# A change to a kernel

A Trainium2 kernel in raw Bass. Each change is traced through the code before it is run; then its result is given, and at the end why.

## The inputs

From the reference program:

~~~python
kernel_name = 'mk_decoder_postln_d1_seqx_r8_a140e9'
~~~

The reference program's inputs, by name, type and shape:

~~~text
x: float32 [32, 100, 128]
ctx_1024: float32 [32, 1444, 128]
L0_attn_W_r: float32 [128, 128]
L0_attn_b_r: float32 [128]
L0_attn_W_k: float32 [128, 128]
L0_attn_b_k: float32 [128]
L0_attn_W_v: float32 [128, 128]
L0_attn_b_v: float32 [128]
L0_attn_W_g: float32 [128, 128]
L0_attn_b_g: float32 [128]
L0_attn_W_o: float32 [128, 128]
L0_attn_b_o: float32 [128]
L0_attn_decay: float32 [16, 1, 1]
L0_attn_eta: float32 [16, 1, 1]
L0_attn_time_mix_r: float32 [1, 1, 128]
L0_attn_time_mix_k: float32 [1, 1, 128]
L0_attn_time_mix_v: float32 [1, 1, 128]
L0_attn_time_mix_g: float32 [1, 1, 128]
L0_attn_gn_weight: float32 [128]
L0_attn_gn_bias: float32 [128]
L0_xattn_Wq: float32 [128, 128]
L0_xattn_bq: float32 [128]
L0_xattn_Wk: float32 [128, 128]
L0_xattn_bk: float32 [128]
L0_xattn_Wv: float32 [128, 128]
L0_xattn_bv: float32 [128]
L0_xattn_Wo: float32 [128, 128]
L0_xattn_bo: float32 [128]
L0_ffn_gate_w: float32 [8, 128]
L0_ffn_gate_b: float32 [8]
L0_ffn_w1: float32 [8, 128, 128]
L0_ffn_b1: float32 [8, 128]
L0_ffn_w2: float32 [8, 128, 128]
L0_ffn_b2: float32 [8, 128]
L0_ffn_w3: float32 [8, 128, 128]
L0_ffn_b3: float32 [8, 128]
~~~

## The kernel

This version passes the check below. Parts that the changes do not touch are left out, as marked.

~~~python
from contextlib import ExitStack
import concourse.bass as bass
from concourse import mybir
F32 = mybir.dt.float32
BF16 = mybir.dt.bfloat16
I32 = mybir.dt.int32
U32 = mybir.dt.uint32
ALU = mybir.AluOpType
ACT = mybir.ActivationFunctionType
AX = mybir.AxisListType
RMAX = bass.bass_isa.ReduceOp.max
B, T, C = 32, 100, 128
H, D = 16, 8
S = 1444
E, TOPK = 8, 2
G = 4
NG = B // G
GT = G * T
Q4 = 4
NQ = H // Q4
# ... lines 21 to 26 stand in the diff
ROWS = SLOTS * 16
UNITS = 2
UC = 4 * 2 * T
KC = (482, 482, 480)
NU = KT * UNITS
SS = 3
# ... lines 33 to 39 left out
def rows_of(t):
    return LAST if t == KT - 1 else 128
def build(nc, xT, xn, ctxT, Wrkvg, brkvg, mix, WoT, vec_c, bias_t, dec_in, eta_in,
          Wq, Wk, Wv, Wxo, gate_wT, gate_b, dec_all_in, headsel_in, w1, w2, w3, b12, b3, ident_in, iota_in, out):
    with ExitStack() as ctx:
        def sb(name, shape, dt=F32):
            return ctx.enter_context(nc.sbuf_tensor(name, shape, dt))
        def sem(name):
            return ctx.enter_context(nc.semaphore(name))
        rkv_d = nc.dram_tensor("rkv_d", (B, T, 3 * C), F32).ap()
        wkv_d = nc.dram_tensor("wkv_d", (B, T, C), F32).ap()
        qparts_d = nc.dram_tensor("qparts_d", (3, C, B * T), BF16).ap()
        kparts_d = nc.dram_tensor("kparts_d", (2, 3, C, S), BF16).ap()
        ident = sb("ident", [128, 128])
# ... lines 54 to 60 left out
        wo_s = sb("wo_s", [C, C])
        vecc = sb("vecc", [C, 4])
        bias_s = sb("bias_s", [T, 4, C])
        dec = sb("dec", [128, Q4])
        root_eta = sb("root_eta", [T, 2 * H])
        wq_s = sb("wq_s", [C, C])
        wk_s = sb("wk_s", [C, C])
        wv_s = sb("wv_s", [C, C])
# ... lines 69 to 72 left out
        x1 = sb("x1", [T, B + 1, C])
        dec_all = sb("dec_all", [1, 2, H])
        clip_test = sb("clip_test", [1, 4, H])
        flags = sb("flags", [1, 4], I32)
        headsel = sb("headsel", [C, H])
        qabs = sb("qabs", [C, B + 1])
# ... lines 79 to 86 stand in the diff
            return v
        at = [0]
# ... lines 89 to 137 stand in the diff
        b3_s = view(carve(C), C, rows=E)
        x2, fin, pr, cw = ([view(carve(G * k), G * k, rows=T).rearrange("p (b n) -> p b n", b=G) for _ in range(2)]
                           for k in (C, C, E, E))
        x2T, h1, h2 = ([view(carve(GT), GT) for _ in range(2)] for _ in range(3))
# ... lines 142 to 145 left out
        ps = ctx.enter_context(nc.psum_tensor("ps", [128, 8, 512], F32))
# ... lines 147 to 152 left out
        proj_done = sem("proj_done")
        bias_done = sem("bias_done")
        sig_done = sem("sig_done")
        gated = sem("gated")
# ... lines 157 to 160 left out
        rkv_out = [sem(f"rkv_out{i}") for i in range(2)]
        rkv_in = sem("rkv_in")
        chain = sem("chain")
# ... lines 164 to 168 left out
        clip_sig = sem("clip_sig")
        clip_flag = sem("clip_flag")
        wkv_ready = sem("wkv_ready")
        wkv_out = sem("wkv_out")
# ... lines 173 to 184 stand in the diff
        kst_in = [sem(f"kst_in{i}") for i in range(2)]
        chore_posted = sem("chore_posted")
        chore_taken = sem("chore_taken")
        score1 = sem("score1")
        score1_read = sem("score1_read")
        rmax_ready = sem("rmax_ready")
        amax_ready = sem("amax_ready")
        scored = sem("scored")
# ... lines 193 to 198 stand in the diff
        flag_ready = sem("flag_ready")
        y_ready = sem("y_ready")
        x2_ready = sem("x2_ready")
        x2T_posted = sem("x2T_posted")
# ... lines 203 to 216 left out
        out_stored = [sem(f"out_stored{i}") for i in range(2)]
# ... lines 218 to 225 left out
        def passed(eng):
            eng.sem_inc(waits_passed, 1)
        def chained(eng, sm, base):
            n = [0]
            def link(ins):
                n[0] += 1
                ins.then_inc(sm, 1)
                eng.wait_ge(sm, base + n[0])
            return link, n
        N_STEP = 13
        @block.sync
# ... lines 237 to 242 stand in the diff
            load_x(0)
            load_x(1)
            for dst, src in ((b_rkvg, brkvg), (ident, ident_in), (iota, iota_in), (wo_s, WoT), (vecc, vec_c), (bias_s, bias_t), (dec, dec_in),
                             (root_eta, eta_in), (wq_s, Wq), (wk_s, Wk), (wv_s, Wv), (wxo_s, Wxo), (gw_s, gate_wT),
                             (gb_s, gate_b), (dec_all, dec_all_in), (headsel, headsel_in)):
                sp.dma_start(dst[:], src).then_inc(consts_in, 16)
            def redistribute(g):
                sp.wait_ge(rkv_out[g % 2], 16 * (g // 2) + 32)
                for q in range(NQ):
# ... lines 252 to 257 stand in the diff
                if g + 3 < NG:
                    sp.wait_ge(proj_done, g + 1 + 2)
                    load_x(g + 3)
                sp.wait_ge(rkv_ready, g + 1)
                sp.dma_start(rkv_d[g * G:(g + 1) * G].rearrange("b t n -> t b n"),
                             rkv_nat[g % 2][:, :, :]).then_inc(rkv_out[g % 2], 16)
# ... lines 264 to 297 stand in the diff
                    passed(sp)
                    sp.dma_start(kparts_d[u, :, :, o:o + w].rearrange("s c n -> c s n"), kpart[:, :, o:o + w]
                                 ).then_inc(kpart_out, 16)
                    o += w
                sp.wait_ge(kpart_out, 16 * 3 * (b + 1))
                passed(sp)
# ... lines 304 to 313 stand in the diff
                    passed(sp)
# ... lines 315 to 321 stand in the diff
            around(B - 2, 0, 0, B - 1)
            around(B - 1, 1, None, 0)
            sp.wait_ge(kst_in[0], 16 * 3 * SLOTS * (B // 2 + 1))
            sp.wait_ge(y_ready, B)
            for dst, src in zip(wexp, (w1, w2, w3)):
                sp.dma_start(dst[:, :, :], src.rearrange("e d o -> d e o")).then_inc(experts_in, 16)
            sp.dma_start(b12_s[:, :, :], b12).then_inc(experts_in, 16)
            sp.dma_start(b3_s[:, :], b3).then_inc(experts_in, 16)
            with sp.Fori(0, NG // 2) as gg:
                for u in range(2):
                    g = gg * 2 + u
                    sp.wait_ge(out_ready, g + 1)
                    passed(sp)
                    sp.dma_start(out[bass.ds(g * G, G)].rearrange("b t n -> t b n"), fin[u][:, :, :]
                                 ).then_inc(out_stored[u], 16)
            for u in range(2):
# ... lines 338 to 343 stand in the diff
                    g = gg * 2 + u
                    pe.wait_ge(xg_in[u], 16 * (gg + 1))
                    pe.wait_ge(bias_done, g + 1)
                    for b in range(G):
                        o = ps[0:T, 4 * u + b, :]
# ... lines 349 to 382 stand in the diff
                for s in range(2):
                    for e in range(2):
                        last = nc.tensor.transpose(ps[0:T, 7, s * 256 + e * 112:s * 256 + e * 112 + 128],
                                                   acc_s[:, s * 200 + e * 100:s * 200 + e * 100 + 100], ident[:])
# ... lines 387 to 428 left out
            def attention(b, u):
# ... lines 430 to 453 left out
                with pe.Else():
                    pe.sem_inc(score1, NU)
                    for n in range(NU):
                        pe.wait_ge(exp_done, NU * (b + 1) + n - SS + 1)
                        scores(u, n).then_inc(scored, 1)
                        if n < 2:
                            pv_unit(b - 1, 1 - u, NU - 2 + n)
                        else:
                            pv_unit(b, u, n - 2)
# ... lines 463 to 481 stand in the diff
            for n in (NU - 2, NU - 1):
                pv_unit(B - 1, 1, n)
            for name in ("sums", "attn", "out"):
                i = CHORE[name] - CHORE["sums"]
                if i == 0:
                    pe.wait_ge(acc_copied, B + 1)
                pe.wait_ge(chore_taken, PRO + NCH * B + i)
# ... lines 489 to 557 left out
        def _(act):
# ... lines 559 to 582 left out
            with act.Else():
                def minus_v(t, u):
                    nc.scalar.activation(prod[u][:, :, :, D], rkv[:, bass.ds(t, 1), 64:96].rearrange(
                        "p o (h d) -> p (o h) d", d=D), ACT.Copy, scale=-1.0).then_inc(act_recur, 1)
                act.wait_ge(recur, 1)
                minus_v(0, 0)
                with act.Fori(0, T // 2) as i:
                    for u in range(2):
                        t = 2 * i + u
                        act.wait_ge(recur, t * STEPS + 1)
                        for h in range(Q4):
                            last = nc.scalar.activation(decayed[:, 64 * h:64 * h + 64],
                                                        state[u][:, 64 * h:64 * h + 64], ACT.Copy,
                                                        scale=dec[:, h:h + 1])
                        last.then_inc(act_recur, 1)
                        minus_v(t + 1, 1 - u)
# ... lines 599 to 608 stand in the diff
                flag = act.value_load(flags[0:1, 1 + u:2 + u], min_val=0, max_val=1)
                with act.If(flag):
                    for n in range(NU):
                        m = rows_of(n // 2)
                        act.wait_ge(dif_ready, NU * b + n + 1)
                        act.wait_ge(pv_done, NU * b + n + 1)
                        nc.scalar.activation(pexp[n % SS][0:m, :], dif[n % 2][0:m, :], ACT.Exp,
                                             scale=float(D) ** -0.5).then_inc(exp_done, 1)
                with act.Else():
                    for n in range(NU):
                        m = rows_of(n // 2)
                        act.wait_ge(pv_done, NU * b + n + 1)
                        act.wait_ge(scored, NU * b + n + 1)
                        nc.scalar.activation(pexp[n % SS][0:m, :].rearrange("p (a n) -> p a n", a=2),
                                             ps[0:m, 2 * (n % SS):2 * (n % SS) + 2, 0:400], ACT.Exp,
                                             scale=float(D) ** -0.5).then_inc(exp_done, 1)
# ... lines 625 to 633 left out
            def relus(g, u, last):
                for e in range(E + 1):
                    if e < E:
                        act.wait_ge(h1_posted, g * E + e + 1)
                        nc.scalar.activation(h1[e % 2][:, :], ps[:, 2 + e % 2, 0:GT], ACT.Relu,
                                             bias=b12_s[:, 0, e:e + 1]).then_inc(h1_ready, 1)
                    if e >= 1:
                        act.wait_ge(h2_posted, g * E + e)
                        act.wait_ge(h3_posted, g * E + e - 2 + 2)
                        nc.scalar.activation(h2[(e - 1) % 2][:, :], ps[:, 4 + (e - 1) % 2, 0:GT], ACT.Relu,
                                             bias=b12_s[:, 1, e - 1:e]).then_inc(h2_ready, 1)
# ... lines 645 to 654 left out
            with act.Fori(0, NG // 2 - 1) as gg:
                relus(gg * 2, 0, False)
                relus(gg * 2 + 1, 1, False)
            relus(NG - 2, 0, False)
# ... lines 659 to 664 stand in the diff
                pool.sem_inc(rprod_ready, 1)
            with pool.Else():
                with pool.Fori(0, T // 2) as i:
                    for u in range(2):
                        t = 2 * i + u
                        pool.wait_ge(recur, (t + 1) * STEPS + 1)
                        nc.gpsimd.tensor_tensor(
                            rprod.rearrange("p (h i j) -> p h i j", h=4, i=D),
                            state[1 - u].rearrange("p (h i j) -> p h i j", h=4, i=D),
                            rkv[:, bass.ds(t, 1), 0:32].rearrange("p o (h d) -> p (o h) d", d=D).unsqueeze(
                                2).broadcast_to([128, 4, D, D]), ALU.mult).then_inc(rprod_ready, 1)
            def maxima(b, u):
# ... lines 677 to 679 left out
                with pool.If(flag):
                    pool.wait_ge(rmax_ready, b + 1)
                    passed(pool)
                    nc.gpsimd.partition_all_reduce(amax[:, :], rmax[:, :], 128, RMAX).then_inc(amax_ready, 1)
                with pool.Else():
                    pool.sem_inc(amax_ready, 1)
            with pool.Fori(0, B // 2) as i:
                maxima(2 * i, 0)
                maxima(2 * i + 1, 1)
# ... lines 689 to 697 stand in the diff
            dve.sem_inc(exp_done, NU)
            link, n = chained(dve, chain, 0)
            for u in range(2):
                link(V.memset(xg[u][:, :, 0:1], 0.0))
            dve.sem_inc(xg_zero, 1)
# ... lines 703 to 715 left out
            n_pre = n[0]
            n_a = 3
# ... lines 718 to 755 left out
            link(V.tensor_tensor(clip_test[:, 2, :], clip_test[:, 2, :], clip_test[:, 0, :], ALU.mult))
            link(V.tensor_tensor(clip_test[:, 1, :], clip_test[:, 1, :], he, ALU.mult))
            link(V.scalar_tensor_tensor(clip_test[:, 3, :], clip_test[:, 2, :], 28.0, clip_test[:, 1, :], ALU.mult,
# ... lines 759 to 766 stand in the diff
                return v.unsqueeze(2).broadcast_to([128, 4, D, D])
            def over_j(v):
                return v.unsqueeze(3).broadcast_to([128, 4, D, D])
# ... lines 770 to 775 left out
            dve.sem_inc(recur, 1)
# ... lines 777 to 832 left out
            last.then_inc(var_ready, 1)
            dve.wait_ge(std_ready, 1)
            link(V.reciprocal(small[:, 84:88], small[:, 80:84]))
            for h in range(4):
                w = wkv[:, 1:T + 1, 8 * h:8 * h + 8]
                last = V.tensor_scalar(w, w, small[:, 64 + 2 * h:65 + 2 * h], small[:, 84 + h:85 + h],
# ... lines 839 to 920 stand in the diff
                dve.wait_ge(chain, base + 1)
                if not isinstance(b, int):
                    dve.wait_ge(amax_ready, b)
                V.tensor_scalar(flags[0:1, 1 + u:2 + u], clip_test[0:1, 0, 0:1], SCORE_BOUND * float(D) ** 0.5,
# ... lines 925 to 941 stand in the diff
            def take_sums(posted, base):
                link, n = chained(dve, chain, base)
                dve.wait_ge(chore_posted, posted)
# ... lines 945 to 949 left out
                V.tensor_tensor(attn[:, :, :], attn[:, :, :], bias_s[:, 1, :].rearrange("p (h d) -> p h d", d=D),
                                ALU.add).then_inc(chore_taken, 1)
            def take_attn(posted):
                dve.wait_ge(chore_posted, posted)
                V.tensor_copy(attnT[:, :], ps[:, 7, 0:T]).then_inc(chore_taken, 1)
            def take_out(b, posted):
                dve.wait_ge(chore_posted, posted)
                xb = x1[:, bass.ds(b, 1), :].rearrange("p o n -> p (o n)")
                V.tensor_tensor(xb, ps[0:T, 7, 0:C], xb, ALU.add).then_inc(chore_taken, 1)
            n_b = 3 * n_k + 1 + n_bound + n_sums
            def chore(b, u, name, base):
# ... lines 961 to 966 stand in the diff
                    take_v(b + 1, 1 - u, int(name[1]), posted)
                elif name == "sums":
                    take_sums(posted, base + 3 * n_k + 1 + n_bound)
# ... lines 970 to 973 left out
            def attention(b, u, base):
# ... lines 975 to 978 left out
                with dve.If(flag):
                    for n in range(NU):
                        un, m = n % 2, rows_of(n // 2)
                        dve.wait_ge(score1, NU * b + n + 1)
                        src = ps[0:m, 2 * (n % SS):2 * (n % SS) + 2, 0:400]
                        dst = rmax[0:m, un * UC:(un + 1) * UC].rearrange("p (a n) -> p a n", a=2)
# ... lines 985 to 992 left out
                    for n in range(NU):
                        un, m = n % 2, rows_of(n // 2)
                        dve.wait_ge(scored, NU * b + n + 1)
                        dve.wait_ge(exp_done, NU * (b + 1) + n - 1)
                        V.tensor_tensor(dif[un][0:m, :].rearrange("p (a n) -> p a n", a=2),
                                        ps[0:m, 2 * (n % SS):2 * (n % SS) + 2, 0:400],
                                        amax[0:m, un * UC:(un + 1) * UC].rearrange("p (a n) -> p a n", a=2),
                                        ALU.subtract).then_inc(dif_ready, 1)
# ... lines 1001 to 1003 left out
                with dve.Else():
                    dve.sem_inc(score1_read, NU)
                    dve.sem_inc(rmax_ready, 1)
# ... lines 1007 to 1019 stand in the diff
            base2 += B * n_b
            copy_sums(B)
            take_sums(PRO + NCH * B + 1, base2)
            take_attn(PRO + NCH * B + 2)
            take_out(B, PRO + NCH * B + 3)
            dve.wait_ge(chore_taken, PRO + NCH * B + 3)
            dve.sem_inc(y_ready, B)
# ... lines 1027 to 1043 left out
            def prepare(link, g, u, part, done):
                def src(b):
# ... lines 1046 to 1126 left out
def kernel(**inputs):
# ... lines 1128 to 1131 left out
    A, X, F = "L0_attn_", "L0_xattn_", "L0_ffn_"
# ... lines 1133 to 1167 left out
~~~

## The check

Each version is built for the chip and then run in the instruction-level simulator with its race detector on. The run must end, and the outputs must be finite and agree with the reference within bounds. A version can fail by a data race, a semaphore race, a deadlock, NaN or inf, wrong values, a read of memory that it has not written, or a refusal by the build. The simulator fills memory that was never written with NaN and refuses most reads of bytes that still belong to an earlier tile.

## Change 1, to the kernel above

~~~diff
--- before.py
+++ after.py
@@ -21,6 +21,7 @@
 KT = (S + 127) // 128
 LAST = S - (KT - 1) * 128
 PAIRS = H // 2
+ARENA = 38800
 SLOTS = 6
 K_PART = (0, 0, 0, 1, 1, 2)
 Q_PART = (0, 1, 2, 0, 1, 0)
@@ -79,8 +80,8 @@
         kabs = sb("kabs", [C, 4])
         kbound = sb("kbound", [C, 1])
         gate = sb("gate", [T, B, C])
-        arena = sb("arena", [128, 39000])
-        def view(off, n, shape=None, dt=F32, rows=128, **dims):
+        arena = sb("arena", [128, ARENA])
+        def view(off, n, dt=F32, rows=128):
             v = arena[0:rows, off:off + n]
             if dt != F32:
                 v = v.bitcast(dt)
@@ -89,49 +90,61 @@
         def carve(n):
             o = at[0]
             at[0] += n
-            assert at[0] <= 39000, at[0]
+            assert at[0] <= ARENA, at[0]
             return o
-        xg = [view(carve(G * (T + 1)), G * (T + 1)).rearrange("p (b t) -> p b t", b=G) for _ in range(2)]
-        nat = [view(carve(G * 512), G * 512, rows=T).rearrange("p (b n) -> p b n", b=G) for _ in range(2)]
-        rkv_nat = [view(carve(G * 3 * C), G * 3 * C, rows=T).rearrange("p (b n) -> p b n", b=G) for _ in range(2)]
-        gsig = view(carve(G * C), G * C, rows=T).rearrange("p (b n) -> p b n", b=G)
+        def per_batch(v):
+            return v.rearrange("p (b n) -> p b n", b=G)
         rkv = view(carve((T + 1) * 96), (T + 1) * 96).rearrange("p (t n) -> p t n", n=96)
+        over_wkv = at[0]
         wkv = view(carve((T + 1) * 32), (T + 1) * 32).rearrange("p (t n) -> p t n", n=32)
-        kv_sq = view(carve(G * 2 * C), G * 2 * C, rows=T).rearrange("p (b n) -> p b n", b=G)
-        nrm = view(carve(G * 2 * H), G * 2 * H, rows=T).rearrange("p (b n) -> p b n", b=G)
         state = [view(carve(256), 256) for _ in range(2)]
         decayed = view(carve(256), 256)
         prod = [view(carve(288), 288).rearrange("p (h i j) -> p h i j", h=4, i=D) for _ in range(2)]
         upd = view(carve(256), 256)
         rprod = view(carve(256), 256)
         small = view(carve(128), 128)
-        s1_end = at[0]
-        at[0] = 0
-        natw = [view(carve(GT * 0 + G * C), G * C, rows=T).rearrange("p (b n) -> p b n", b=G) for _ in range(2)]
-        xin = [view(carve(G * C), G * C, rows=T).rearrange("p (b n) -> p b n", b=G) for _ in range(2)]
-        attT = view(carve(GT), GT)
-        osum = view(carve(G * C), G * C, rows=T).rearrange("p (b n) -> p b n", b=G)
-        x1T = view(carve(GT), GT)
-        qres = view(carve(GT), GT)
-        qpart = view(carve(3 * GT // 2), 3 * GT // 2, dt=BF16).rearrange("p (s n) -> p s n", s=3)
-        bst = view(carve(64), 64)
-        at[0] = 0
-        ctx_s = [view(carve(S), S) for _ in range(2)]
+        stage2 = at[0]
+        at[0] = over_wkv
+        xg = [per_batch(view(carve(G * (T + 1)), G * (T + 1))) for _ in range(2)]
+        gsig = per_batch(view(carve(G * C), G * C, rows=T))
+        kv_sq = per_batch(view(carve(G * 2 * C), G * 2 * C, rows=T))
+        nrm = per_batch(view(carve(G * 2 * H), G * 2 * H, rows=T))
+        assert at[0] <= over_wkv + (T + 1) * 32
+        at[0] = stage2
+        kst0 = carve(PAIRS * S // 2)
         kres = view(carve(KC[0]), KC[0])
         kpart = view(carve(3 * S // 2), 3 * S // 2, dt=BF16).rearrange("p (s n) -> p s n", s=3)
-        kst = [view(carve(PAIRS * S // 2), PAIRS * S // 2, dt=BF16, rows=ROWS).rearrange("p (h n) -> p h n", h=PAIRS)
-               for _ in range(2)]
+        over_k = at[0]
+        ctx_s = [view(carve(S), S) for _ in range(2)]
         qst = [view(carve(PAIRS * T), PAIRS * T, dt=BF16, rows=ROWS).rearrange(
             "p (h e t) -> p h e t", h=PAIRS, e=2) for _ in range(2)]
         vst = [view(carve(KT * 256), KT * 256).rearrange("p (k h n) -> p k h n", k=KT, h=PAIRS) for _ in range(2)]
         pexp = [view(carve(UC), UC) for _ in range(SS)]
-        dif = [view(carve(UC), UC) for _ in range(2)]
-        rmax = view(carve(2 * UC), 2 * UC)
-        amax = view(carve(2 * UC), 2 * UC)
         acc_s = view(carve(4 * T), 4 * T)
         rden = view(carve(H), H, rows=T)
         attn = view(carve(C), C, rows=T).rearrange("p (h d) -> p h d", h=H)
         attnT = view(carve(T), T)
+        at[0] = kst0
+        rkv_nat = [per_batch(view(carve(G * 3 * C), G * 3 * C, rows=T)) for _ in range(2)]
+        nat = [per_batch(view(carve(G * 512), G * 512, rows=T)) for _ in range(2)]
+        assert at[0] <= over_k
+        at[0] = 0
+        natw = [per_batch(view(carve(G * C), G * C, rows=T)) for _ in range(2)]
+        xin = [per_batch(view(carve(G * C), G * C, rows=T)) for _ in range(2)]
+        osum = [per_batch(view(carve(G * C), G * C, rows=T)) for _ in range(2)]
+        attT = [view(carve(GT), GT) for _ in range(2)]
+        x1T = [view(carve(GT), GT) for _ in range(2)]
+        qpart = [view(carve(3 * GT // 2), 3 * GT // 2, dt=BF16).rearrange("p (s n) -> p s n", s=3) for _ in range(2)]
+        qres = view(carve(GT), GT)
+        bst = view(carve(64), 64)
+        assert at[0] <= over_wkv
+        at[0] = 0
+        kst = [view(o, PAIRS * S // 2, dt=BF16, rows=ROWS).rearrange("p (h n) -> p h n", h=PAIRS)
+               for o in (kst0, carve(PAIRS * S // 2))]
+        dif = [view(carve(UC), UC) for _ in range(2)]
+        rmax = view(carve(2 * UC), 2 * UC)
+        amax = view(carve(2 * UC), 2 * UC)
+        assert at[0] <= stage2
         at[0] = 0
         wexp = [view(carve(E * C), E * C).rearrange("p (e n) -> p e n", e=E) for _ in range(3)]
         b12_s = view(carve(2 * E), 2 * E).rearrange("p (l e) -> p l e", l=2)
@@ -173,12 +186,17 @@
         var_ready = sem("var_ready")
         std_ready = sem("std_ready")
         natw_in = [sem(f"natw_in{i}") for i in range(2)]
-        natw_used = sem("natw_used")
-        xin_used = sem("xin_used")
-        pe_c = sem("pe_c")
-        dve_c = sem("dve_c")
+        wkvT_posted = sem("wkvT_posted")
+        attT_ready = sem("attT_ready")
+        o_posted = sem("o_posted")
+        x_added = sem("x_added")
+        x1_ready = sem("x1_ready")
+        x1T_posted = sem("x1T_posted")
+        x1T_ready = sem("x1T_ready")
+        q_posted = sem("q_posted")
+        q_high = sem("q_high")
         qpart_ready = sem("qpart_ready")
-        q_out = sem("q_out")
+        q_out = [sem(f"q_out{i}") for i in range(2)]
         ctx_in = [sem(f"ctx_in{i}") for i in range(2)]
         kpart_ready = sem("kpart_ready")
         kpart_out = sem("kpart_out")
@@ -193,6 +211,7 @@
         dif_ready = sem("dif_ready")
         exp_done = sem("exp_done")
         pv_done = sem("pv_done")
+        pool_set = sem("pool_set")
         stage2_set = sem("stage2_set")
         acc_copied = sem("acc_copied")
         kbound_ready = sem("kbound_ready")
@@ -237,6 +256,9 @@
         def _(sp):
             def load_x(g):
                 sp.dma_start(xg[g % 2][:, :, 1:T + 1], xT[:, g * G:(g + 1) * G, :]).then_inc(xg_in[g % 2], 16)
+            def load_ctx(b, u):
+                sp.dma_start(ctx_s[u][:, :], ctxT[bass.ds(b, 1)].rearrange("o c n -> (o c) n")
+                             ).then_inc(ctx_in[u], 16)
             for dst, src in ((wrkvg, Wrkvg), (mix_s, mix)):
                 sp.dma_start(dst[:], src).then_inc(wrkvg_in, 16)
             sp.wait_ge(xg_zero, 1)
@@ -252,6 +274,8 @@
                     sp.dma_start(rkv[32 * q + g * G:32 * q + g * G + G, 0:T, :].rearrange("p t (w n) -> p t w n", w=3),
                                  rkv_d[g * G:(g + 1) * G].rearrange("b t (w q n) -> q b t w n", w=3, q=NQ)[q]
                                  ).then_inc(rkv_in, 16)
+            load_ctx(0, 0)
+            load_ctx(1, 1)
             sp.wait_ge(proj_done, 1 + 1)
             load_x(2)
             for g in range(NG):
@@ -264,34 +288,7 @@
                 if g:
                     redistribute(g - 1)
             redistribute(NG - 1)
-            sp.wait_ge(wkv_ready, 1)
-            for q in range(NQ):
-                sp.dma_start(wkv_d[:, :, 32 * q:32 * q + 32], wkv[32 * q:32 * q + 32, 1:T + 1, :]).then_inc(wkv_out, 16)
-            sp.wait_ge(wkv_out, 16 * NQ)
-            with sp.Fori(0, NG // 2) as gg:
-                for u in range(2):
-                    g = gg * 2 + u
-                    sp.wait_ge(qpart_ready, g + 1)
-                    passed(sp)
-                    sp.dma_start(natw[u][:, :, :], wkv_d[bass.ds(g * G, G)].rearrange("b t n -> t b n")
-                                 ).then_inc(natw_in[u], 16)
-                    sp.dma_start(xin[u][:, :, :], xn[bass.ds(g * G, G)].rearrange("b t n -> t b n")
-                                 ).then_inc(natw_in[u], 16)
-                    sp.wait_ge(qpart_ready, g + 2)
-                    passed(sp)
-                    sp.dma_start(qparts_d[:, :, bass.ds(g * GT, GT)].rearrange("s c n -> c s n"),
-                                 qpart[:, :, :]).then_inc(q_out, 16)
-                    sp.wait_ge(q_out, 16 * (g + 1) + 16)
-                    passed(sp)
-            def load_ctx(b, u):
-                sp.dma_start(ctx_s[u][:, :], ctxT[bass.ds(b, 1)].rearrange("o c n -> (o c) n")
-                             ).then_inc(ctx_in[u], 16)
-            def move_parts(b, src, u):
-                for s in range(SLOTS):
-                    for e in range(2):
-                        sp.dma_start(qst[u][16 * s + 8 * e:16 * s + 8 * e + 8, :, e, :],
-                                     qparts_d[Q_PART[s], :, bass.ds(src * T, T)].rearrange(
-                                         "(h e p) n -> e p h n", e=2, p=8)[e]).then_inc(kst_in[u], 16)
+            def move_k(b, u):
                 o = 0
                 for i, w in enumerate(KC):
                     sp.wait_ge(kpart_ready, b * 3 + i + 1)
@@ -304,10 +301,43 @@
                 for s in range(SLOTS):
                     sp.dma_start(kst[u][16 * s:16 * s + 16, :, :],
                                  kparts_d[u, K_PART[s]].rearrange("(h p) n -> p h n", p=16)).then_inc(kst_in[u], 16)
-            sp.wait_ge(stage2_set, 1)
-            load_ctx(0, 0)
-            load_ctx(1, 1)
-            move_parts(0, 0, 0)
+            def move_q(src, u):
+                for s in range(SLOTS):
+                    for e in range(2):
+                        sp.dma_start(qst[u][16 * s + 8 * e:16 * s + 8 * e + 8, :, e, :],
+                                     qparts_d[Q_PART[s], :, bass.ds(src * T, T)].rearrange(
+                                         "(h e p) n -> e p h n", e=2, p=8)[e]).then_inc(kst_in[u], 16)
+            move_k(0, 0)
+            sp.wait_ge(wkv_ready, 1)
+            for q in range(NQ):
+                sp.dma_start(wkv_d[:, :, 32 * q:32 * q + 32], wkv[32 * q:32 * q + 32, 1:T + 1, :]).then_inc(wkv_out, 16)
+            sp.wait_ge(wkv_out, 16 * NQ)
+            def load_group(g, u):
+                sp.dma_start(natw[u][:, :, :], wkv_d[bass.ds(g * G, G)].rearrange("b t n -> t b n")
+                             ).then_inc(natw_in[u], 16)
+                sp.dma_start(xin[u][:, :, :], xn[bass.ds(g * G, G)].rearrange("b t n -> t b n")
+                             ).then_inc(natw_in[u], 16)
+            def store_q(g, u):
+                sp.wait_ge(qpart_ready, g + 1)
+                passed(sp)
+                sp.dma_start(qparts_d[:, :, bass.ds(g * GT, GT)].rearrange("s c n -> c s n"),
+                             qpart[u][:, :, :]).then_inc(q_out[u], 16)
+            load_group(0, 0)
+            load_group(1, 1)
+            sp.wait_ge(x_added, 1)
+            load_group(2, 0)
+            with sp.Fori(0, NG // 2 - 1) as gg:
+                for u in range(2):
+                    g = gg * 2 + u
+                    store_q(g, u)
+                    sp.wait_ge(x_added, g + 2)
+                    passed(sp)
+                    load_group((g + 3) % NG, 1 - u)
+            store_q(NG - 2, 0)
+            store_q(NG - 1, 1)
+            for u in range(2):
+                sp.wait_ge(q_out[u], 16 * (NG // 2 + 1))
+            move_q(0, 0)
             def around(b, u, nxt, src):
                 if nxt is not None:
                     sp.wait_ge(chore_posted, PRO + NCH * b)
@@ -315,7 +345,8 @@
                     load_ctx(nxt, u)
                 sp.wait_ge(scored, NU * b + 1)
                 passed(sp)
-                move_parts(b + 1, src, 1 - u)
+                move_q(src, 1 - u)
+                move_k(b + 1, 1 - u)
             with sp.Fori(0, B // 2 - 1) as i:
                 around(2 * i, 0, 2 * i + 2, 2 * i + 1)
                 around(2 * i + 1, 1, 2 * i + 3, 2 * i + 2)
@@ -338,6 +369,15 @@
                 sp.wait_ge(out_stored[u], 16 * (NG // 2 + 1))
         @block.tensor
         def _(pe):
+            def project_k(u, i):
+                o = sum(KC[:i])
+                return nc.tensor.matmul(ps[:, 7, 0:KC[i]], wk_s[:], ctx_s[u][:, o:o + KC[i]], start=True, stop=True)
+            def project_v(u, i):
+                for t in range(4 * i, 4 * i + 4):
+                    m = rows_of(t)
+                    last = nc.tensor.matmul(ps[0:m, 7, t % 4 * C:(t % 4 + 1) * C],
+                                            ctx_s[u][:, t * 128:t * 128 + m], wv_s[:], start=True, stop=True)
+                return last
             pe.wait_ge(mixed_w, 2)
             with pe.Fori(0, NG // 2) as gg:
                 for u in range(2):
@@ -349,34 +389,38 @@
                         nc.tensor.matmul(o, xg[u][:, b, 1:T + 1], w_now[:, :, :], start=True, stop=False)
                         last = nc.tensor.matmul(o, xg[u][:, b, 0:T], w_prev[:, :, :], start=False, stop=True)
                     last.then_inc(proj_done, 1)
-            with pe.Fori(0, NG // 2) as gg:
+            pe.wait_ge(ctx_in[0], 16)
+            for i, name in enumerate(("k0", "k1", "k2", "v0", "v1", "v2")):
+                if i:
+                    pe.wait_ge(chore_taken, i)
+                else:
+                    pe.wait_ge(bias_done, NG + 2)
+                (project_k if name[0] == "k" else project_v)(0, int(name[1])).then_inc(chore_posted, 1)
+            def output_projection(g, u):
+                pe.wait_ge(natw_in[u], 16 * (g - u) + 32)
+                for b in range(G):
+                    last = nc.tensor.transpose(ps[:, u, b * T:(b + 1) * T], natw[u][:, b, :], ident[0:T, 0:T])
+                last.then_inc(wkvT_posted, 1)
+                pe.wait_ge(attT_ready, g + 1)
+                for b in range(G):
+                    last = nc.tensor.matmul(ps[0:T, 2 + u, b * C:(b + 1) * C], attT[u][:, b * T:(b + 1) * T], wo_s[:],
+                                            start=True, stop=True)
+                last.then_inc(o_posted, 1)
+            def q_projection(g, u):
+                pe.wait_ge(x1_ready, g + 1)
+                for b in range(G):
+                    last = nc.tensor.transpose(ps[:, 4 + u, b * T:(b + 1) * T], osum[u][:, b, :], ident[0:T, 0:T])
+                last.then_inc(x1T_posted, 1)
+                pe.wait_ge(x1T_ready, g + 1)
+                nc.tensor.matmul(ps[:, 6 + u, 0:GT], wq_s[:], x1T[u][:, :], start=True, stop=True).then_inc(q_posted, 1)
+            output_projection(0, 0)
+            with pe.Fori(0, NG // 2 - 1) as gg:
                 for u in range(2):
-                    g = gg * 2 + u
-                    pe.wait_ge(natw_in[u], 32 * (gg + 1))
-                    pe.wait_ge(dve_c, g * 4 + 1)
-                    for b in range(G):
-                        last = nc.tensor.transpose(ps[:, 0, b * T:(b + 1) * T], natw[u][:, b, :], ident[0:T, 0:T])
-                    last.then_inc(pe_c, 1)
-                    pe.wait_ge(dve_c, g * 4 + 2)
-                    for b in range(G):
-                        last = nc.tensor.matmul(ps[0:T, 1, b * C:(b + 1) * C], attT[:, b * T:(b + 1) * T], wo_s[:],
-                                                start=True, stop=True)
-                    last.then_inc(pe_c, 1)
-                    pe.wait_ge(dve_c, g * 4 + 3)
-                    for b in range(G):
-                        last = nc.tensor.transpose(ps[:, 2, b * T:(b + 1) * T], osum[:, b, :], ident[0:T, 0:T])
-                    last.then_inc(pe_c, 1)
-                    pe.wait_ge(dve_c, g * 4 + 4)
-                    nc.tensor.matmul(ps[:, 3, 0:GT], wq_s[:], x1T[:, :], start=True, stop=True).then_inc(pe_c, 1)
-            def project_k(u, i):
-                o = sum(KC[:i])
-                return nc.tensor.matmul(ps[:, 7, 0:KC[i]], wk_s[:], ctx_s[u][:, o:o + KC[i]], start=True, stop=True)
-            def project_v(u, i):
-                for t in range(4 * i, 4 * i + 4):
-                    m = rows_of(t)
-                    last = nc.tensor.matmul(ps[0:m, 7, t % 4 * C:(t % 4 + 1) * C],
-                                            ctx_s[u][:, t * 128:t * 128 + m], wv_s[:], start=True, stop=True)
-                return last
+                    output_projection(gg * 2 + u + 1, 1 - u)
+                    q_projection(gg * 2 + u, u)
+            output_projection(NG - 1, 1)
+            q_projection(NG - 2, 0)
+            q_projection(NG - 1, 1)
             def bound():
                 return nc.tensor.matmul(ps[0:1, 7, 0:H], kbound[:], headsel[:], start=True, stop=True)
             def sums():
@@ -463,19 +507,11 @@
                         for at, name in CHORES:
                             if at == n:
                                 chore(b, u, name)
-            pe.wait_ge(stage2_set, 2)
+            pe.wait_ge(stage2_set, 1)
+            pe.wait_ge(kbound_ready, 1)
             for n in range(2):
                 pv(1, n, 1, 0)
-            pe.wait_ge(ctx_in[0], 16)
-            for i, name in enumerate(("k0", "k1", "k2", "v0", "bound", "v1", "v2")):
-                if i:
-                    pe.wait_ge(chore_taken, i)
-                if name == "bound":
-                    pe.wait_ge(kbound_ready, 1)
-                    last = bound()
-                else:
-                    last = (project_k if name[0] == "k" else project_v)(0, int(name[1]))
-                last.then_inc(chore_posted, 1)
+            bound().then_inc(chore_posted, 1)
             with pe.Fori(0, B // 2) as i:
                 attention(2 * i, 0)
                 attention(2 * i + 1, 1)
@@ -599,10 +635,28 @@
             act.wait_ge(var_ready, 1)
             nc.scalar.activation(small[:, 80:84], small[:, 64:72].rearrange("p (h n) -> p h n", n=2)[:, :, 1],
                                  ACT.Sqrt, bias=eps_s[:]).then_inc(std_ready, 1)
-            with act.Fori(0, NG) as g:
+            def scaled_wkv(g, u):
+                act.wait_ge(wkvT_posted, g + 1)
+                nc.scalar.activation(attT[u][:, :], ps[:, u, 0:GT], ACT.Identity, scale=vecc[:, 0:1],
+                                     bias=vecc[:, 1:2]).then_inc(attT_ready, 1)
+            def x1_and_q(g, u):
                 act.wait_ge(var_ready, g + 2)
                 nc.scalar.activation(bst[0:T, 40:44], bst[0:T, 32:40].rearrange("p (h n) -> p h n", n=2)[:, :, 1],
                                      ACT.Sqrt, bias=eps_s[0:T]).then_inc(std_ready, 1)
+                act.wait_ge(x1T_posted, g + 1)
+                nc.scalar.activation(x1T[u][:, :], ps[:, 4 + u, 0:GT], ACT.Copy).then_inc(x1T_ready, 1)
+                act.wait_ge(q_posted, g + 1)
+                act.wait_ge(q_out[u], 8 * (g - u) + 16)
+                nc.scalar.activation(qpart[u][:, 0, :], ps[:, 6 + u, 0:GT], ACT.Identity, bias=vecc[:, 2:3]
+                                     ).then_inc(q_high, 1)
+            scaled_wkv(0, 0)
+            with act.Fori(0, NG // 2 - 1) as gg:
+                for u in range(2):
+                    scaled_wkv(gg * 2 + u + 1, 1 - u)
+                    x1_and_q(gg * 2 + u, u)
+            scaled_wkv(NG - 1, 1)
+            x1_and_q(NG - 2, 0)
+            x1_and_q(NG - 1, 1)
             def exps(b, u):
                 act.wait_ge(flag_ready, b + 1)
                 passed(act)
@@ -659,6 +713,20 @@
             relus(NG - 1, 1, True)
         @block.gpsimd
         def _(pool):
+            n = 0
+            for u in range(2):
+                nc.gpsimd.memset(qst[u][:, :, :, :], 0.0).then_inc(pool_set, 1)
+                nc.gpsimd.memset(vst[u][:, :, :, :], 0.0).then_inc(pool_set, 1)
+                n += 2
+                pool.wait_ge(pool_set, n)
+                for e in range(2):
+                    nc.gpsimd.memset(vst[u][:, :, :, 16 * e + D:16 * e + D + 1], 1.0).then_inc(pool_set, 1)
+                    n += 1
+            for i in (1, 2):
+                nc.gpsimd.memset(pexp[i][:, :], 1.0).then_inc(pool_set, 1)
+                n += 1
+            pool.wait_ge(pool_set, n)
+            pool.sem_inc(stage2_set, 1)
             pool.wait_ge(clip_flag, 1)
             may_clip = pool.value_load(flags[0:1, 0:1], min_val=0, max_val=1)
             with pool.If(may_clip):
@@ -689,9 +757,9 @@
         @block.vector
         def _(dve):
             V = nc.vector
-            for freed in (proj_done, qpart_ready, bias_done, bias_done, dve_c, gated):
+            for freed in (proj_done, bias_done, bias_done, gated):
                 dve.sem_inc(freed, 1)
-            for stored in (*rkv_out, q_out, *out_stored):
+            for stored in (*rkv_out, *q_out, *out_stored):
                 dve.sem_inc(stored, 16)
             for freed in (pv_done, amax_ready, rprod_ready):
                 dve.sem_inc(freed, 1)
@@ -759,8 +827,44 @@
                                         ALU.subtract))
             link(V.tensor_reduce(clip_test[:, 0, 0:1], clip_test[:, 3, :], AX.X, ALU.min))
             V.tensor_scalar(flags[0:1, 0:1], clip_test[:, 0, 0:1], 0.0, None, ALU.is_lt).then_inc(clip_flag, 1)
+            n_pre += NG * n_a + n[0]
+            n_k, n_bound, n_sums = 3, 1, 2
+            def take_k(b, i, posted, base):
+                link, n = chained(dve, chain, base)
+                o, w = sum(KC[:i]), KC[i]
+                p = ps[:, 7, 0:w]
+                hi, mid, lo = (kpart[:, j, o:o + w] for j in range(3))
+                if not isinstance(b, int):
+                    dve.wait_ge(kpart_out, 16 * (3 * b + i - 2))
+                dve.wait_ge(chore_posted, posted)
+                link(V.tensor_scalar(hi, p, vecc[:, 3:4], None, ALU.add))
+                V.scalar_tensor_tensor(kres[:, 0:w], p, vecc[:, 3:4], hi, ALU.add, ALU.subtract
+                                       ).then_inc(chore_taken, 1)
+                dve.wait_ge(chore_taken, posted)
+                link(V.tensor_copy(mid, kres[:, 0:w]))
+                V.tensor_tensor(lo, kres[:, 0:w], mid, ALU.subtract).then_inc(kpart_ready, 1)
+                link(V.tensor_reduce(kabs[:, i:i + 1], hi, AX.X, ALU.max, apply_absolute_value=True))
+                assert n[0] == n_k
+                if i == 2:
+                    V.tensor_reduce(kabs[:, 3:4], kabs[:, 0:3], AX.X, ALU.max).then_inc(chain, 1)
+                    dve.wait_ge(chain, base + n_k + 1)
+            def bound_scores(b):
+                V.tensor_tensor(kbound[:], kabs[:, 3:4], qabs[:, bass.ds(b, 1)], ALU.mult).then_inc(kbound_ready, 1)
+            def take_v(b, u, i, posted):
+                dve.wait_ge(chore_posted, posted)
+                if not isinstance(b, int):
+                    dve.wait_ge(pv_done, NU * (b - 1) + 4)
+                dst = vst[u].rearrange("p k h (e n) -> p (k h e) n", e=2)
+                src = ps[:, 7, :].rearrange("p (k n) -> p k n", n=D)
+                if i < 2:
+                    V.tensor_copy(dst[:, 64 * i:64 * i + 64, 0:D], src).then_inc(chore_taken, 1)
+                else:
+                    V.tensor_copy(dst[:, 128:176, 0:D], src[:, 0:48, :])
+                    V.tensor_copy(dst[0:LAST, 176:192, 0:D], src[0:LAST, 48:64, :]).then_inc(chore_taken, 1)
+            for i in range(3):
+                take_k(0, i, i + 1, n_pre + n_k * i)
+            n_pre += 3 * n_k + 1
             dve.wait_ge(rkv_in, 16 * NQ * NG)
-            n_pre += NG * n_a + n[0]
             def vec_of(tile, t, o):
                 return tile[:, bass.ds(t, 1), o:o + 32].rearrange("p o (h d) -> p (o h) d", d=D)
             def over_i(v):
@@ -839,82 +943,64 @@
                                        ALU.subtract, ALU.mult)
             last.then_inc(wkv_ready, 1)
             n_norm = n[0]
-            n_c = 11
-            with dve.Fori(0, NG // 2) as gg:
-                for u in range(2):
-                    g = gg * 2 + u
-                    link, n = chained(dve, chain, g * n_c + n_pre + n_norm)
-                    dve.wait_ge(pe_c, g * 4 + 1)
-                    V.tensor_scalar(attT[:, :], ps[:, 0, 0:GT], vecc[:, 0:1], vecc[:, 1:2], ALU.mult,
-                                    ALU.add).then_inc(dve_c, 1)
-                    dve.wait_ge(pe_c, g * 4 + 2)
-                    link(V.tensor_tensor(osum[:, :, :], ps[0:T, 1, :].rearrange("p (b n) -> p b n", b=G),
-                                         bias_s[:, 0, :].unsqueeze(1).broadcast_to([T, G, C]), ALU.add))
-                    link(V.tensor_tensor(osum[:, :, :], osum[:, :, :], gate[:, bass.ds(g * G, G), :], ALU.mult))
-                    link(V.tensor_tensor(osum[:, :, :], osum[:, :, :], xin[u][:, :, :], ALU.add))
-                    for b in range(G):
-                        last = V.bn_stats(bst[0:T, 6 * b:6 * b + 6], osum[:, b, :])
-                    link(last)
-                    passed(dve)
-                    for b in range(G):
-                        last = V.bn_aggr(bst[0:T, 32 + 2 * b:34 + 2 * b], bst[0:T, 6 * b:6 * b + 6])
-                    last.then_inc(var_ready, 1)
-                    dve.wait_ge(std_ready, g + 2)
-                    link(V.reciprocal(bst[0:T, 44:48], bst[0:T, 40:44]))
-                    for b in range(G):
-                        last = V.tensor_scalar(osum[:, b, :], osum[:, b, :], bst[0:T, 32 + 2 * b:33 + 2 * b],
-                                               bst[0:T, 44 + b:45 + b], ALU.subtract, ALU.mult)
-                    last.then_inc(dve_c, 1)
-                    dve.wait_ge(dve_c, g * 4 + 3)
-                    link(V.tensor_tensor(x1[:, bass.ds(g * G + 1, G), :], osum[:, :, :],
-                                         bias_s[:, 2, :].unsqueeze(1).broadcast_to([T, G, C]), ALU.add))
-                    dve.wait_ge(pe_c, g * 4 + 3)
-                    V.tensor_copy(x1T[:, :], ps[:, 2, 0:GT]).then_inc(dve_c, 1)
-                    dve.wait_ge(pe_c, g * 4 + 4)
-                    dve.wait_ge(q_out, 16 * g + 16)
-                    link(V.tensor_scalar(qpart[:, 0, :], ps[:, 3, 0:GT], vecc[:, 2:3], None, ALU.add))
-                    link(V.scalar_tensor_tensor(qres[:, :], ps[:, 3, 0:GT], vecc[:, 2:3], qpart[:, 0, :], ALU.add,
-                                                ALU.subtract))
-                    link(V.tensor_copy(qpart[:, 1, :], qres[:, :]))
-                    link(V.tensor_tensor(qpart[:, 2, :], qres[:, :], qpart[:, 1, :], ALU.subtract))
-                    link(V.tensor_reduce(qabs[:, bass.ds(g * G, G)], qpart[:, 0, :].rearrange(
-                        "p (b t) -> p b t", b=G), AX.X, ALU.max, apply_absolute_value=True))
-                    dve.sem_inc(qpart_ready, 1)
-                    dve.sem_inc(dve_c, 1)
-                    assert n[0] == n_c, n
-            base2 = n_pre + n_norm + NG * n_c
+            dve.wait_ge(stage2_set, 1)
+            for i in range(3):
+                take_v(0, 0, i, 4 + i)
+            n_mix, n_split = 4, 3
+            def mix_in(link, g, u):
+                dve.wait_ge(o_posted, g + 1)
+                link(V.tensor_tensor(osum[u][:, :, :], per_batch(ps[0:T, 2 + u, :]),
+                                     bias_s[:, 0, :].unsqueeze(1).broadcast_to([T, G, C]), ALU.add))
+                link(V.tensor_tensor(osum[u][:, :, :], osum[u][:, :, :], gate[:, bass.ds(g * G, G), :], ALU.mult))
+                V.tensor_tensor(osum[u][:, :, :], osum[u][:, :, :], xin[u][:, :, :], ALU.add).then_inc(x_added, 1)
+                dve.wait_ge(x_added, g + 1)
+                for b in range(G):
+                    last = V.bn_stats(bst[0:T, 6 * b:6 * b + 6], osum[u][:, b, :])
+                link(last)
+                passed(dve)
+                for b in range(G):
+                    last = V.bn_aggr(bst[0:T, 32 + 2 * b:34 + 2 * b], bst[0:T, 6 * b:6 * b + 6])
+                last.then_inc(var_ready, 1)
+            def split_q(link, g, u):
+                dve.wait_ge(q_high, g + 1)
+                link(V.scalar_tensor_tensor(qres[:, :], ps[:, 6 + u, 0:GT], vecc[:, 2:3], qpart[u][:, 0, :], ALU.add,
+                                            ALU.subtract))
+                link(V.tensor_copy(qpart[u][:, 1, :], qres[:, :]))
+                V.tensor_tensor(qpart[u][:, 2, :], qres[:, :], qpart[u][:, 1, :], ALU.subtract
+                                ).then_inc(qpart_ready, 1)
+                dve.wait_ge(qpart_ready, g + 1)
+                link(V.tensor_reduce(qabs[:, bass.ds(g * G, G)], qpart[u][:, 0, :].rearrange("p (b t) -> p b t", b=G),
+                                     AX.X, ALU.max, apply_absolute_value=True))
+            def normalise_x1(link, g, u):
+                dve.wait_ge(std_ready, g + 2)
+                link(V.reciprocal(bst[0:T, 44:48], bst[0:T, 40:44]))
+                for b in range(G):
+                    last = V.tensor_scalar(osum[u][:, b, :], osum[u][:, b, :], bst[0:T, 32 + 2 * b:33 + 2 * b],
+                                           bst[0:T, 44 + b:45 + b], ALU.subtract, ALU.mult)
+                last.then_inc(x1_ready, 1)
+                dve.wait_ge(x1_ready, g + 1)
+                V.tensor_tensor(x1[:, bass.ds(g * G + 1, G), :], osum[u][:, :, :],
+                                bias_s[:, 2, :].unsqueeze(1).broadcast_to([T, G, C]), ALU.add)
+            def x1_group(g, u, base, split):
+                link, n = chained(dve, chain, base)
+                mix_in(link, g, u)
+                if split:
+                    split_q(link, g - 1, 1 - u)
+                normalise_x1(link, g, u)
+                assert n[0] == n_mix + split * n_split, n
+            base_c = n_pre + n_norm
+            x1_group(0, 0, base_c, False)
+            base_c += n_mix
+            n_c = n_mix + n_split
+            with dve.Fori(0, NG // 2 - 1) as gg:
+                x1_group(gg * 2 + 1, 1, gg * (2 * n_c) + base_c, True)
+                x1_group(gg * 2 + 2, 0, gg * (2 * n_c) + base_c + n_c, True)
+            x1_group(NG - 1, 1, base_c + (NG - 2) * n_c, True)
+            base2 = base_c + (NG - 1) * n_c
             link, n = chained(dve, chain, base2)
-            for u in range(2):
-                link(V.memset(qst[u][:, :, :, :], 0.0))
-                link(V.memset(vst[u][:, :, :, :], 0.0))
-                for e in range(2):
-                    link(V.memset(vst[u][:, :, :, 16 * e + D:16 * e + D + 1], 1.0))
-            link(V.memset(pexp[1][:, :], 1.0))
-            link(V.memset(pexp[2][:, :], 1.0))
+            split_q(link, NG - 1, 1)
             base2 += n[0]
-            dve.sem_inc(stage2_set, 2)
-            n_k, n_bound, n_sums = 3, 1, 2
-            def take_k(b, i, posted, base):
-                link, n = chained(dve, chain, base)
-                o, w = sum(KC[:i]), KC[i]
-                p = ps[:, 7, 0:w]
-                hi, mid, lo = (kpart[:, j, o:o + w] for j in range(3))
-                if not isinstance(b, int):
-                    dve.wait_ge(kpart_out, 16 * (3 * b + i - 2))
-                dve.wait_ge(chore_posted, posted)
-                link(V.tensor_scalar(hi, p, vecc[:, 3:4], None, ALU.add))
-                V.scalar_tensor_tensor(kres[:, 0:w], p, vecc[:, 3:4], hi, ALU.add, ALU.subtract
-                                       ).then_inc(chore_taken, 1)
-                dve.wait_ge(chore_taken, posted)
-                link(V.tensor_copy(mid, kres[:, 0:w]))
-                V.tensor_tensor(lo, kres[:, 0:w], mid, ALU.subtract).then_inc(kpart_ready, 1)
-                link(V.tensor_reduce(kabs[:, i:i + 1], hi, AX.X, ALU.max, apply_absolute_value=True))
-                assert n[0] == n_k
-                if i == 2:
-                    V.tensor_reduce(kabs[:, 3:4], kabs[:, 0:3], AX.X, ALU.max).then_inc(chain, 1)
-                    dve.wait_ge(chain, base + n_k + 1)
-                    V.tensor_tensor(kbound[:], kabs[:, 3:4], qabs[:, bass.ds(b, 1)], ALU.mult
-                                    ).then_inc(kbound_ready, 1)
+            bound_scores(0)
             def take_bound(b, u, posted, base):
                 dve.wait_ge(chore_posted, posted)
                 V.tensor_reduce(clip_test[0:1, 0, 0:1], ps[0:1, 7, 0:H], AX.X, ALU.max).then_inc(chain, 1)
@@ -925,17 +1011,6 @@
                                 None, ALU.is_gt).then_inc(flag_ready, 1)
                 dve.wait_ge(flag_ready, b + 1)
                 dve.sem_inc(chore_taken, 1)
-            def take_v(b, u, i, posted):
-                dve.wait_ge(chore_posted, posted)
-                if not isinstance(b, int):
-                    dve.wait_ge(pv_done, NU * (b - 1) + 4)
-                dst = vst[u].rearrange("p k h (e n) -> p (k h e) n", e=2)
-                src = ps[:, 7, :].rearrange("p (k n) -> p k n", n=D)
-                if i < 2:
-                    V.tensor_copy(dst[:, 64 * i:64 * i + 64, 0:D], src).then_inc(chore_taken, 1)
-                else:
-                    V.tensor_copy(dst[:, 128:176, 0:D], src[:, 0:48, :])
-                    V.tensor_copy(dst[0:LAST, 176:192, 0:D], src[0:LAST, 48:64, :]).then_inc(chore_taken, 1)
             def copy_sums(b):
                 dve.wait_ge(pv_done, NU * b + 3)
                 V.tensor_copy(acc_s[:, :], ps[:, 6, 0:4 * T]).then_inc(acc_copied, 1)
@@ -961,6 +1036,8 @@
                 posted = PRO + NCH * b + CHORE[name] + 1
                 if name[0] == "k":
                     take_k(b + 1, int(name[1]), posted, base + n_k * int(name[1]))
+                    if name == "k2":
+                        bound_scores(b + 1)
                 elif name == "bound":
                     take_bound(b + 1, 1 - u, posted, base + 3 * n_k + 1)
                 elif name[0] == "v":
@@ -1007,13 +1084,8 @@
                     dve.sem_inc(dif_ready, NU)
                     for _, name in CHORES:
                         chore(b, u, name, base)
-            for i in range(3):
-                take_k(0, i, i + 1, base2 + n_k * i)
-            take_v(0, 0, 0, 4)
-            take_bound(0, 0, 5, base2 + 3 * n_k + 1)
-            take_v(0, 0, 1, 6)
-            take_v(0, 0, 2, 7)
-            base2 += 3 * n_k + 1 + n_bound
+            take_bound(0, 0, 7, base2)
+            base2 += n_bound
             with dve.Fori(0, B // 2) as i:
                 attention(2 * i, 0, i * (2 * n_b) + base2)
                 attention(2 * i + 1, 1, i * (2 * n_b) + base2 + n_b)
~~~

### Trace

1. Hunks in order.
- Constants and arena: 38800 columns, new overlays.
- Semaphores: `pe_c`/`dve_c` split up, `q_out` doubled, `pool_set` added.
- SP: ctx loads early; `move_parts` split into `move_q`/`move_k`; `load_group`/`store_q` pipeline.
- PE: prologue k/v chores after stage 1; query path over banks 0-7.
- ACT: `attT`, `x1T` and `qpart` high part.
- Pool: memsets of `qst`, `vst`, `pexp`.
- DVE: prologue `take_k` before the recurrence, `take_v` after it, software-pipelined groups, bound last.

2. Arena by columns.
- `rkv` 0..9696, `wkv` ..12928, recurrence buffers ..14912.
- Over `wkv`: 808+512+1024+128 ends at 12168, under 12928.
- `kst[0]` 14912..20688, `kres` ..21170, `kpart` ..23336, `ctx_s` ..26224, `qst` ..27824, `vst` ..33968, `pexp` ..36368, the rest to 37012.
- `rkv_nat` 14912..17984, `nat` ..22080.
- Query group at 0: `natw` 0..1024, `xin` ..2048, `osum` ..3072, `attT` ..3872, `x1T` ..4672, `qpart` ..5872, `qres` ..6272, `bst` ..6336.
- `kst[1]` 0..5776, `dif` ..7376, `rmax` ..8976, `amax` ..10576.
All asserts on printed names hold.

3. Do early ctx loads or Pool memsets hit stage 1? They start at column 23336, above `nat`'s end at 22080. Pool waits for 2, then 6, then the full count before `stage2_set`; DVE waits for that before `take_v`, and PE before `pv`. No clash. The ones memsets follow a wait on the zero memsets.

4. Can `move_k(0, 0)` overwrite `rkv_nat`? `redistribute(6)` and `redistribute(7)` each wait for 16*3+32 = 80 on their `rkv_out`, the initial 16 plus four stores. All stores have ended. `nat` lies under `kst[0]`, `kres` and `kpart`; `take_k` comes after PE's `bias_done >= NG + 2` and DVE's stage-1 work. The exact stage-1 readers are left out, so only the printed gates can be stated.

5. Prologue counts. PE posts k0,k1,k2,v0,v1,v2 as 1..6, waiting for `chore_taken` 1..5 between them; DVE takes 1..3, then 4..6. `bound` posts 7 and DVE takes it as 7, the previous number. It may reuse bank 7 because `kbound_ready` is incremented by DVE after both `take_v(…, 2)` and the last `split_q`. Chain: three takes of 3, one extra for `kabs`, giving `3 * n_k + 1`. This closes.

6. PSUM in the query pipeline, group g.
- Banks `u`: PE waited for `attT_ready` of g-2.
- Banks `2+u`: group g's load is issued only after `x_added >= g-1`, which is the read of g-2, and PE waits for that load.
- Banks `4+u`: PE waited for `x1T_ready` of g-2.
- Banks `6+u`: `split_q(g-2)` runs on DVE before `x1_ready` for g.
- ACT and DVE both read `6+u`, but DVE waits for `q_high`.
At the end, `kbound_ready` follows `split_q(7)`, so `pv` and the scores have free banks.

7. SBUF in the pipeline. `qpart[u]` rewrite at g=2 waits for `q_out[0] >= 8*2+16 = 32`: initial 16 plus store 0. At g=7, `8*6+16 = 64`: initial plus groups 1,3,5. DVE's `qabs` reduction of g-2 precedes `x1_ready` of g. `osum[u]` is rewritten after DVE passed `q_high` of g-2, which follows PE's transpose of it. `bst[40:44]` is rewritten after `var_ready` from a later DVE instruction. Link counts are 4 for mixing and 3 for splitting: osum add, multiply, stats, reciprocal; qres, copy, reduction. With `n_c = 7`, group 7 starts at `base_c + 6*7`, after 1..6. These agree.

8. `natw_in`: PE waits for `16*(g-u)+32`: g=0 gives 32, g=2 gives 64, g=6 gives 128; slot 1 at g=7 gives 128. Each `load_group` adds 32. SP issues (0,0), (1,1), (2,0), then the loop of three trips:
- g=0: `load_group(3, 1)` after `x_added >= 2`.
- g=1: `load_group(4, 0)`.
- g=2: group 5, slot 1.
- g=3: group 6, slot 0.
- g=4: group 7, slot 1.
- g=5, u=1: `load_group((5+3) % 8, 0)`, so group 0 into slot 0 again.
Slot 0 has thus five loads (0,2,4,6,0) and `natw_in[0]` ends at 160. The contents are useless, but the write is real.

9. Who waits for that fifth load? PE's highest wait on `natw_in[0]` is 128, for group 6. DVE reads `xin` on the strength of PE's wait. After the loop SP executes `store_q(6,0)`, `store_q(7,1)`, waits for both `q_out[u] >= 80`, and issues `move_q(0, 0)`. None of these covers `natw_in[0]` at 160. Query stores and the extra load are separate DMAs, so `q_out` says nothing about it.

10. Who next touches those bytes? The load writes `natw[0]`, columns 0..512, and `xin[0]`, columns 1024..1536, on partitions 0..99. In `around(0, 0, …)`, `move_k(1, 1)` writes `kst[1]`, columns 0..5776 of partitions 0..95. Its gates are `scored >= 1`, `kpart_ready` 4..6 and `kpart_out >= 96`. `scored` comes from PE, whose past includes `kst_in[0]` loads and `kbound_ready`, but no wait that counts the fifth load. PE then reads `kst[1]` as score operands.

11. Does one issuing engine order the two writes? Both are on SP's queue. The Trainium skill's DMA page says data writes of two DMAs on one engine and queue are not ordered, and that the completion semaphore is the ordering available. Issuing order alone therefore closes nothing between these two writes. The unchanged tail waits on `kst_in[0]` for `B // 2 + 1` rounds before loading `wexp`, thereby draining the wasted last `kst[0]` move; there is no matching drain here for `natw_in[0]`.

12. Could values also go wrong? The extra load is issued long before `move_k(1, 1)`, so in time it probably lands first and the numbers stay right. The missing order remains on every schedule. No deadlock shows: SP's needs in the loop, `qpart_ready` g+1 and `x_added` g+2, are met by DVE, which mixes g+1 before splitting g.

13. Remaining places. `move_q` plus `move_k` still adds 12+6 = 18 DMAs per round, equal to 3*SLOTS. `move_q(0,0)` reads `qparts_d` after both `q_out` reach 80. The first `load_group` follows `wkv_out`, and `rkv` is no longer needed there: DVE waited for ACT and has finished the recurrence. These close.

14. Ranking: the only fault found is the unawaited wrap-around `load_group(0, 0)` at g=5, two SBUF DMA writes overlapping `kst[1]` with nothing between them. It is present on every schedule and should be reported by the race detector at the first `move_k(1, 1)`. Forecast: a data race.

Verdict before the run: it fails with a data race (chance of passing: 12 in 100).

### Result

The version failed with a semaphore race.

~~~text
SemaphoreRace: The program ends on core 0 but no engine of the core is ordered after these semaphore increments. Wait for each on core 0 before the program ends (a plain Pool drain also waits for Pool's own DMAs):
  semaphore $130 natw_in0: SP (I-222) (incremented it to 144), SP (I-223) (incremented it to 160)
~~~

## Trying a fix

Steps 8 and 9 found it: 144 and 160 on natw_in0 are the two DMAs of the wrapped `load_group` at g = 5, u = 1, while PE's highest wait there is 128. SP must wait for 160 before `move_q(0, 0)`, which also orders the later `kst[1]` writes.

~~~diff
--- before.py
+++ after.py
@@ -338,4 +338,5 @@
             for u in range(2):
                 sp.wait_ge(q_out[u], 16 * (NG // 2 + 1))
+            sp.wait_ge(natw_in[0], 16 * (NG + 2))
             move_q(0, 0)
             def around(b, u, nxt, src):
~~~

Slot 0 receives five loads of 32, without any initial increment, so the new wait for 16 * 10 = 160 is reached and counts both named DMAs. Slot 1 ends at 128, which PE awaits for group 7. The loads depend on nothing after the wait, so no deadlock arises. The earlier run reached the program's end, which weighs against another race, but a wrong value may still have been hidden. Chance of passing: 90 in 100.

The patched version passed the check.

The run confirms that the wait for 160 closes the reported race, with nothing else failing; the patched version was not run on a chip. The patch cures the fault. It keeps the useless fifth load, and `move_q(0, 0)` now also waits for that load. "SP must wait" before `move_q(0, 0)` is too strong: a wait before `move_k(1, 1)` would order both. The other place to mend is the wrapped load itself, `(g + 3) % NG`.

## Why change 1 failed

The rule comes from the message: some engine has to be ordered after every DMA's semaphore increment before the program ends. Before the change, each group loaded its own `natw[u]` and `xin[u]`, and PE's `pe.wait_ge(natw_in[u], 32 * (gg + 1))` counted every load.

For a chip, damage to `kst[1]` does not follow. The DMA page of the Trainium skill leaves the data writes of two DMAs on one queue unordered, but it also says that a completion increment lands only after every earlier write from its DMA engine. `store_q(NG - 1, 1)` is issued after the fifth load on the same queue, and SP waits for its `q_out[1]`. By the page's rule for the engine count, that store of 128 partitions uses all 16 engines, and the load of 100 partitions uses 10 of them. So the page speaks for the load's data having landed before `move_k(1, 1)`; neither version was run on a chip.

The trace in hindsight. Step 8 holds, and step 9 holds for the increments of `natw_in[0]`. Step 14 went wrong in the kind of failure and in its place, "at the first `move_k(1, 1)`". The run got past that point and the message names no pair of overlapping writes. What was not weighed is the semaphore itself: a DMA's increment that no engine is ordered after by the end is a fault without any overlap. The printed tail pointed there, since it waits for leftovers: `sp.wait_ge(kst_in[0], 16 * 3 * SLOTS * (B // 2 + 1))` and `sp.wait_ge(out_stored[u], 16 * (NG // 2 + 1))`. Step 11 noted the missing drain but used it only for the data overlap. Step 9's "`q_out` says nothing about it" goes too far for the data, for the reason given above, and so do the missing order of step 12 and the "nothing between them" of step 14; no wait counts the two increments of `natw_in[0]`, and those are what the message names.

Step 5's reason for reusing bank 7 holds: `split_q(link, NG - 1, 1)` reads that bank and precedes `bound_scores(0)`. Its words "the previous number" are wrong for `bound`, which was taken as 5 before (`take_bound(0, 0, 5, base2 + 3 * n_k + 1)`). The total of seven is unchanged.

The overlap with `kst[1]` is now ordered in the patched version, since SP waits for the fifth load before it issues `move_k(1, 1)`.

To carry over. When a prefetching loop wraps its index with a modulo, compare the final value of the load's semaphore with the highest wait on it; a surplus increment that no engine is ordered after by the end of the program is a semaphore race for this checker, whatever bytes the load overwrites.
